# A change to a kernel

A Trainium2 kernel in raw Bass for eight cores. Each change is traced through the code before it is run; then its result is given, and at the end why.

## The inputs

From the reference program:

~~~python
kernel_name = 'mk_seq_postln_d1_jaxref_2048_784d1f'
def setup_inputs(seed: int = 0):
    np.random.seed(seed)
    _w = jnp.asarray
    def _L0_attn_setup():
        import jax, jax.numpy as jnp
        import numpy as np
        NUM_HEADS = 16
        HEAD_DIM = 128
        key = jax.random.key(seed)
        x = jax.random.normal(key, (2, 2048, 2048), dtype=jnp.float32)
        return {'x': x}
    _L0_attn_in = _L0_attn_setup()
    def _L0_ffn_setup():
        import jax, jax.numpy as jnp
        import numpy as np
        from jax import lax
        H = 2048
        I = 1408
        E = 16
        TOP_K = 6
        IS = 2 * I
        def _swiglu(x, w13_, w2_):
            gu = x @ w13_.T
            g, u = jnp.split(gu, 2, axis=-1)
            return jax.nn.silu(g) * u @ w2_.T
        key = jax.random.key(seed)
        ks = jax.random.split(key, 6)
        return {'hidden_states': jax.random.normal(ks[0], (1, 2048, H), jnp.float32), 'gate_w': jax.random.normal(ks[1], (E, H), jnp.float32) * 0.02, 'w13': jax.random.normal(ks[2], (E, 2 * I, H), jnp.float32) * 0.02, 'w2': jax.random.normal(ks[3], (E, H, I), jnp.float32) * 0.02, 'sw13': jax.random.normal(ks[4], (2 * IS, H), jnp.float32) * 0.02, 'sw2': jax.random.normal(ks[5], (H, IS), jnp.float32) * 0.02}
    _L0_ffn_in = _L0_ffn_setup()
    _d = {
        "L0_attn_x": _L0_attn_in["x"],
        "L0_ffn_gate_w": _L0_ffn_in["gate_w"],
        "L0_ffn_w13": _L0_ffn_in["w13"],
        "L0_ffn_w2": _L0_ffn_in["w2"],
        "L0_ffn_sw13": _L0_ffn_in["sw13"],
        "L0_ffn_sw2": _L0_ffn_in["sw2"],
    }
    _x0 = _d["L0_attn_x"]
    _d["L0_attn_x"] = jax.random.normal(jax.random.fold_in(jax.random.key(seed), 1), (4, 2048, 2048), dtype=_x0.dtype)
    del _x0
    return _d
~~~

## The kernel

This version passes the check below. Parts that the changes do not touch are left out, as marked.

~~~python
import numpy as np
import ml_dtypes
import concourse.bass as bass
import concourse.mybir as mybir
from concourse import bacc
from concourse.bass_utils import run_bass_kernel_spmd
F32 = mybir.dt.float32
BF16 = mybir.dt.bfloat16
I32 = mybir.dt.int32
I16 = mybir.dt.int16
U32 = mybir.dt.uint32
U8 = mybir.dt.uint8
AF = mybir.ActivationFunctionType
ALU = mybir.AluOpType
AX = mybir.AxisListType
B = 4
L = 2048
H = 2048
NH = 16
NT = 8
NE = 16
IC = 11
SCALE = 1.0 / float(np.sqrt(128.0))
CBIG = 1.0e30
CAP = 1024
TORD = [0, 4, 1, 5, 2, 6, 3, 7]
N_LIST = [16, 14, 12, 10, 8, 6, 4, 2]
SEQ = [0, 7, 1, 6, 2, 5, 3, 4]
STEPS = 8 * NH
LAG = 6
VW = 130
JORD = [x for i in range(11) for x in (i, 11 + i)]
SJORD = [x for i in range(22) for x in (i, 22 + i)]
def build_program(nc):
    d_xmy = nc.dram_tensor("xmy", [1024, H], F32, kind="ExternalInput").ap()
    d_xv = nc.dram_tensor("xv", [NH, 128, L], F32, kind="ExternalInput").ap()
    d_xk = nc.dram_tensor("xk", [NH, 128, L], F32, kind="ExternalInput").ap()
    d_w13 = nc.dram_tensor("w13t", [NE, 11, 128, 4096], F32, kind="ExternalInput").ap()
    d_sw13 = nc.dram_tensor("sw13t", [22, 128, 4096], F32, kind="ExternalInput").ap()
    d_w2 = nc.dram_tensor("w2t", [NE, 4, 128, IC * 512], F32, kind="ExternalInput").ap()
    d_sw2 = nc.dram_tensor("sw2t", [8, 128, IC * 512], F32, kind="ExternalInput").ap()
    d_gw = nc.dram_tensor("gwt", [16, 128, 16], F32, kind="ExternalInput").ap()
    d_id = nc.dram_tensor("identb", [128, 128], BF16, kind="ExternalInput").ap()
    d_mask = nc.dram_tensor("maskb", [128, 256], BF16, kind="ExternalInput").ap()
    d_one = nc.dram_tensor("onesb", [128, 128], BF16, kind="ExternalInput").ap()
    d_lts = nc.dram_tensor("ltsm", [128, 128], BF16, kind="ExternalInput").ap()
    d_gcon = nc.dram_tensor("gcon", [128, 48], F32, kind="ExternalInput").ap()
    d_tokid = nc.dram_tensor("tokid", [128, 8], I32, kind="ExternalInput").ap()
    d_out = nc.dram_tensor("out", [1024, H], F32, kind="ExternalOutput").ap()
    d_x1 = nc.dram_tensor("x1rows", [1024, H], BF16, kind="Internal").ap()
    d_list = nc.dram_tensor("toklist", [128 * 128, 1], I32, kind="Internal").ap()
    d_ybase = nc.dram_tensor("ybase", [128, NE * 32], F32, kind="ExternalInput").ap()
    d_y = nc.dram_tensor("yrows", [2 * CAP, H], BF16, kind="Internal").ap()
    d_yaddr = nc.dram_tensor("yaddr", [1, NE * 32], I32, kind="Internal").ap()
    y_bytes = d_y.bitcast(U8).rearrange("r c -> (r c)")
    from contextlib import ExitStack
    with ExitStack() as ctx:
        def sb(name, cols, dt):
            return ctx.enter_context(nc.sbuf_tensor(name, [128, cols], dt))
        def sem(name):
            return ctx.enter_context(nc.semaphore(name))
        stream = sb("stream", NT * H, F32)
        xt = sb("xt", NT * H, BF16)
        arena = sb("arena", 25600, BF16)
        wbufs = [sb(f"wb{i}", 4096, BF16) for i in range(4)]
# ... lines 66 to 70 left out
        sgs = [sb("sg0", 512, F32), sb("sg1", 512, F32)]
        comb = sb("comb", NT * 16, F32)
        cidx = sb("cidx", NT * 16, I32)
        tlist = sb("tlist", 128, I32)
        ridx = sb("ridx", NT * 6, I32)
        nreg = sb("nreg", NE * 10, I16)
        gcon = sb("gconb", 48, F32)
        tokid = sb("tokidb", 8, I32)
        stv = sb("stat", 96, F32)
        ps_big = ctx.enter_context(nc.psum_tensor("pb_big", [128, 2048], F32))
        ps_small = ctx.enter_context(nc.psum_tensor("pb_small", [128, 1024], F32))
        pbth = [ctx.enter_context(nc.psum_tensor(f"pbt{i}", [128, 1024], BF16)) for i in "AB"]
        pbs = [ps_big[:, 512 * i:512 * i + 512] for i in range(4)]
        pbs += [ps_small[:, 512 * i:512 * i + 512] for i in range(2)]
        pb4, pb5 = pbs[4], pbs[5]
        s_xin = [sem(f"s_xin{i}") for i in range(NT)]
        s_const = sem("s_const")
        s_constc = sem("s_constc")
# ... lines 89 to 107 left out
        s_cast = sem("s_cast")
        s_x1 = sem("s_x1")
        s_gmm = sem("s_gmm")
        s_gmx = sem("s_gmx")
# ... lines 112 to 124 left out
        s_silu = sem("s_silu")
# ... lines 126 to 131 left out
        s_addr = sem("s_addr")
        s_yz = sem("s_yz")
        s_addrd = sem("s_addrd")
        s_comb = sem("s_comb")
        def ar(off, n):
            return arena[:, off:off + n]
        VB = [xt[:, 2080 * i:2080 * i + 16 * VW] for i in range(3)]
        KTB = [ar(15360 + 2048 * i, 2048) for i in range(2)]
        KIN = [wbufs[i][:].bitcast(F32) for i in range(2)]
        VIN = [wbufs[2 + i][:].bitcast(F32) for i in range(2)]
        IDT, ONE = idb[:], oneb[:]
        def units(i):
            ncols = N_LIST[SEQ[i % 8]] * 128
            return [(0, 1024), (1024, ncols)] if i % 2 == 0 else [(0, ncols)]
        def unit_no(i, u):
            return 3 * (i // 2) + (u if i % 2 == 0 else 2)
        def s_psum(i):
            return ps_big if i % 2 == 0 else ps_small
        def p_buf(i):
            r = i // 2 % 3
            return xt[:, 6240 + 2048 * r:8288 + 2048 * r] if i % 2 == 0 else xt[:, 12384 + 1024 * r:13408 + 1024 * r]
        def pt_buf(i):
            r = i // 2 % 5
            return ar(2048 * r, 2048) if i % 2 == 0 else ar(10240 + 1024 * r, 1024)
        def pt_use(i):
            return 16 * (i // 10 + 1)
        def o_psum(i):
            return pbth[i % 2][:].bitcast(F32)
        def junk(n):
            return ar(16384, H) if n == 0 else ar(0, H)
        XR0, CB0, H0 = 0, 8192, 14336
        ZERO = ar(H0 + 10080, 512)
        GWS = ar(H0 + 11008, 256)
        def scratch(off, cols):
            return ar(H0 + 4096 + 2 * off, 2 * cols).bitcast(F32)
        def st_tile(tt):
            return stream[:, tt * H:(tt + 1) * H]
        def x1r(tt):
            return ar(tt * H, H)
        def xrow(t):
            return ar(XR0 + (t % 4) * H, H)
        def yslot(i):
            return ar(CB0 + i * 512, 512)
        def cbuf(t):
            return ar(CB0 + (t % 3) * H, H)
        def hcol(k, half):
            return ar(H0 + k * 1024 + half * 512, 512)
        def m1_no(e, k):
            return 22 + e * 11 + k
        def m2_bank(n):
            return pbs[n % 6][:, 0:512]
        def turn_after(g, i):
            return 3 * g + i if i < 3 and 3 * g + i < 8 else None
        def m2_no(e, g, i):
            return 64 + e * 32 + g * 8 + i
        def xr_use(e, t):
            return 2 * e + t // 4 + 1
        def cb_use(e, t):
            return (8 * e + t) // 3 + 1
        def cslot(e, t):
            return (8 * e + t) % 3
        with nc.Block() as block:
            @block.sync
            def _(E):
                def load_k(h):
                    if h >= 2:
                        E.wait_ge(s_kcast, h - 1)
                    E.dma_start(out=KIN[h % 2], in_=d_xk[h]).then_inc(s_kin[h % 2], 16)
                def load_v(h):
                    if h >= 2:
                        E.wait_ge(s_vcast, h - 1)
                    E.dma_start(out=VIN[h % 2], in_=d_xv[h]).then_inc(s_vin[h % 2], 16)
                load_k(0)
                load_v(0)
                load_k(1)
                load_v(1)
                for i in range(STEPS):
                    h, idx = divmod(i, 8)
                    ncols = N_LIST[SEQ[idx]] * 128
                    if idx == 0 and h + 2 < NH:
                        load_k(h + 2)
                    elif idx == 4 and h + 2 < NH:
                        load_v(h + 2)
                    E.wait_ge(s_exp, unit_no(i, 1) + 1)
                    if i >= 10:
                        E.wait_ge(s_pv, i - 9)
                    E.dma_start_transpose(out=pt_buf(i)[:, 0:ncols].rearrange("p (k r) -> p k r", r=128),
                                          in_=p_buf(i)[:, 0:ncols]).then_inc(s_pt[i % 10], 16)
                    if h == 0:
                        tt = SEQ[idx]
                        E.dma_start(out=st_tile(tt), in_=d_xmy[tt * 128:(tt + 1) * 128, :]).then_inc(s_xin[tt], 16)
                E.wait_ge(s_fill, 1)
                for a in range(2 * CAP // 128):
                    E.dma_start(out=d_y[a * 128:(a + 1) * 128, :].rearrange("p (k c) -> p k c", c=512),
                                in_=ZERO.unsqueeze(1).to_broadcast([128, 4, 512])).then_inc(s_yz, 16)
                E.dma_start(out=d_list.rearrange("(p c) o -> p (c o)", p=128), in_=tlist[:]
                            ).then_inc(s_filled, 16)
                for idx, tt in enumerate(SEQ):
                    E.wait_ge(s_cast, idx + 1)
                    E.dma_start_transpose(
                        out=xt[:].rearrange("p (hc t) -> p hc t", hc=16)[:, :, tt * 128:(tt + 1) * 128],
                        in_=x1r(tt)).then_inc(s_xt, 16)
                    E.dma_start(out=d_x1[tt * 128:(tt + 1) * 128, :], in_=x1r(tt)).then_inc(s_x1, 16)
                E.wait_ge(s_addr, 1)
                E.dma_start(out=d_yaddr, in_=scratch(1280, 512)[0:1, :].bitcast(I32)).then_inc(s_addrd, 16)
                E.wait_ge(s_ids, 16 * 48)
                E.dma_start(out=tlist[:], in_=d_list.rearrange("(p c) o -> p (c o)", p=128)
                            ).then_inc(s_list, 16)
                E.wait_ge(s_addrd, 16)
                for e in range(NE):
                    if e > 1:
                        E.wait_ge(s_comb, 8 * (e - 1))
                    for g in range(4):
                        n0 = e * 32 + g * 8
                        regs = [E.alloc_register(f"yaddr{n0 + i}") for i in range(8)]
                        E.load(regs, d_yaddr[0:1, n0:n0 + 8])
                        at = [E.snap(r, donate=True) for r in regs]
                        for i in range(8):
                            n = m2_no(e, g, i)
                            rows = y_bytes[bass.ds(at[i], 128 * 2 * H)].rearrange("(p c) -> p c", p=128)
                            E.wait_ge(s_m2ev[n % 2], n // 2 + 1)
                            E.dma_start(out=rows[:, 0:1024], in_=yslot(i).bitcast(U8),
                                        bounds_check="skip_entire_dma").then_inc(s_y[i], 16)
                        for r in regs:
                            E.free_register(r)
                for idx, tt in enumerate(SEQ):
                    E.wait_ge(s_ln, NT + idx + 1)
                    E.dma_start(out=d_out[tt * 128:(tt + 1) * 128, :], in_=st_tile(tt)
                                ).then_inc(s_out, 16)
                E.wait_ge(s_out, 16 * NT)
            @block.gpsimd
            def _(E):
                def cast_k(h):
                    E.wait_ge(s_kin[h % 2], 16 * (h // 2 + 1))
                    if h >= 2:
                        E.wait_ge(s_qk, 12 * (h - 1))
                    E.tensor_copy(KTB[h % 2], KIN[h % 2]).then_inc(s_kcast, 1)
                def cast_v(h):
                    E.wait_ge(s_vin[h % 2], 16 * (h // 2 + 1))
                    if h >= 3:
                        E.wait_ge(s_pv, 8 * (h - 2))
                    E.tensor_copy(VB[h % 3].rearrange("p (kt d) -> p kt d", d=VW)[:, :, 0:128],
                                  VIN[h % 2].rearrange("p (kt d) -> p kt d", d=128)).then_inc(s_vcast, 1)
                def load_w13(j):
                    if j >= 22 + NE * 11:
                        return
                    if j >= 4:
                        E.wait_ge(s_m1u, j - 3)
                    src = d_sw13[j] if j < 22 else d_w13[(j - 22) // 11, (j - 22) % 11]
                    E.dma_start(out=wbufs[j % 4][:], in_=src).then_inc(s_w13[j % 4], 16)
                def load_w2(wj):
                    if wj >= 8 + NE * 4:
                        return
                    if wj >= 2:
                        E.wait_ge(s_m2, 8 * (wj - 1))
                    src = d_sw2[wj] if wj < 8 else d_w2[(wj - 8) // 4, (wj - 8) % 4]
                    E.dma_start(out=wsbufs[wj % 2][:], in_=src).then_inc(s_w2[wj % 2], 16)
                def fetch_rows(e, t):
                    if e >= NE:
                        return
                    if t >= 4:
                        E.wait_ge(s_tr[1], 8 * e + t - 3)
                    elif e > 0:
                        E.wait_ge(s_tr[1], 8 * e + t - 3)
                    E.indirect_dma_start(
                        out=xrow(t), out_offset=None, in_=d_x1,
                        in_offset=bass.IndirectOffsetOnAxis(
                            ap=tlist[:, e * 8 + t:e * 8 + t + 1].bitcast(U32), axis=0),
                        bounds_check=last_row, oob_is_err=False).then_inc(s_xr[t % 4], 16)
                def fetch_y(e, t):
                    if e < 0:
                        return
                    if t == 0:
                        for i in range(8):
                            E.wait_ge(s_y[i], 16 * 4 * (e + 1))
                    if 8 * e + t >= 3:
                        E.wait_ge(s_comb, 8 * e + t - 2)
                    E.indirect_dma_start(
                        out=ar(CB0 + cslot(e, t) * H, H), out_offset=None, in_=d_y,
                        in_offset=bass.IndirectOffsetOnAxis(
                            ap=cidx[:, t * 16 + e:t * 16 + e + 1].bitcast(U32), axis=0),
                        bounds_check=last_y, oob_is_err=False).then_inc(s_cb[cslot(e, t)], 16)
                last_row, last_y, last_id = (E.alloc_register(n) for n in ("last_row", "last_y", "last_id"))
                E.reg_mov(last_row, 1023)
                E.reg_mov(last_y, 2 * CAP - 1)
                E.reg_mov(last_id, 128 * 128 - 1)
                for h in range(NH):
                    cast_k(h)
                    cast_v(h)
                    if h == 1:
                        E.dma_start(out=GWS.rearrange("p (a b) -> p a b", b=16),
                                    in_=d_gw.rearrange("a p b -> p a b")).then_inc(s_gw, 16)
                E.wait_ge(s_kcast, NH)
                E.wait_ge(s_vcast, NH)
                E.wait_ge(s_pv, STEPS)
                for j in range(4):
                    load_w13(j)
                E.wait_ge(s_xt, 16 * NT)
                for wj in range(2):
                    load_w2(wj)
                for j in range(11):
                    load_w13(j + 4)
                    if j == 2:
                        E.wait_ge(s_idx, 1)
                        E.wait_ge(s_filled, 16)
                    if j >= 3:
                        for n in range(6 * (j - 3), 6 * (j - 2)):
                            tt, r = divmod(n, 6)
                            E.indirect_dma_start(
                                out=d_list, out_offset=bass.IndirectOffsetOnAxis(
                                    ap=ridx[:, n:n + 1].bitcast(U32), axis=0),
                                in_=tokid[:, tt:tt + 1], in_offset=None,
                                bounds_check=last_id, oob_is_err=False).then_inc(s_ids, 16)
                for wj in range(4):
                    load_w2(wj + 2)
                for j in range(11, 22):
                    load_w13(j + 4)
                    if j == 13:
                        E.wait_ge(s_list, 16)
                        E.wait_ge(s_x1, 16 * NT)
                        for t in range(4):
                            fetch_rows(0, t)
                for wj in range(4, 8):
                    if wj < 6:
                        for t in ((4, 5, 6), (7,))[wj - 4]:
                            fetch_rows(0, t)
                    load_w2(wj + 2)
                E.wait_ge(s_cbz, 1)
                for e in range(NE):
                    for k in range(11):
                        load_w13(m1_no(e, k) + 4)
                        if k == 1:
                            for t in range(3):
                                fetch_y(e - 1, t)
                        elif 4 <= k <= 8:
                            fetch_y(e - 1, k - 1)
                        if k in (2, 3, 9, 10):
                            fetch_rows(e + 1, {2: 0, 3: 1, 9: 2, 10: 3}[k])
                    for g in range(4):
                        if g < 2:
                            for t in ((4, 5, 6), (7,))[g]:
                                fetch_rows(e + 1, t)
                        load_w2(8 + e * 4 + g + 2)
                for t in range(8):
                    fetch_y(NE - 1, t)
            @block.tensor
            def _(E):
                def scores(i):
                    h, idx = divmod(i, 8)
                    ncols = N_LIST[SEQ[idx]] * 128
                    for u, (lo, hi) in enumerate(units(i)):
                        n = unit_no(i, u)
# ... lines 384 to 393 left out
                def values(i):
                    h, idx = divmod(i, 8)
                    N = N_LIST[SEQ[idx]]
                    E.wait_ge(s_pt[i % 10], pt_use(i))
                    if i >= 2:
                        E.wait_ge(s_pvev, i - 1)
                    for kt in range(N):
                        ins = E.matmul(o_psum(i)[:, 0:129], pt_buf(i)[:, kt * 128:(kt + 1) * 128],
                                       VB[h % 3][:, kt * VW:kt * VW + 129],
                                       start=(kt == 0), stop=(kt == N - 1))
                    ins.then_inc(s_pv, 1)
                E.wait_ge(s_const, 32)
                E.wait_ge(s_fill, 1)
                for i in range(STEPS + LAG):
                    if i < STEPS:
                        h = i // 8
                        if i % 8 == 0:
                            E.wait_ge(s_kcast, h + 1)
                        scores(i)
                    if i >= LAG:
                        h = (i - LAG) // 8
                        if (i - LAG) % 8 == 0:
                            E.wait_ge(s_vcast, h + 1)
                        values(i - LAG)
                E.wait_ge(s_constc, 16 * 5)
                E.wait_ge(s_gw, 16)
                E.wait_ge(s_xt, 16 * NT)
                for hc in range(16):
                    for tt in range(NT):
                        ins = E.matmul(pb4[:, tt * 16:(tt + 1) * 16],
                                       xt[:, hc * 1024 + tt * 128: hc * 1024 + (tt + 1) * 128],
                                       GWS[:, hc * 16:(hc + 1) * 16],
                                       start=(hc == 0 and tt == 0), stop=(hc == 15 and tt == NT - 1),
                                       skip_group_check=True)
                ins.then_inc(s_gmm, 1)
                def positions():
                    mask = ar(H0 + 10752, 128)
                    E.wait_ge(s_msk, 1)
                    E.matmul(pb5[:, 0:128], ltsb[:], mask, start=True, stop=False, skip_group_check=True)
                    for t in range(NT):
                        for t2 in range(t + 1, NT):
                            E.matmul(pb5[:, t2 * 16:(t2 + 1) * 16], ONE, mask[:, t * 16:(t + 1) * 16],
                                     start=False, stop=False, skip_group_check=True)
                    for t in range(NT):
                        ins = E.matmul(pb5[:, 128:144], ONE, mask[:, t * 16:(t + 1) * 16],
                                       start=False, stop=(t == NT - 1), skip_group_check=True)
                    ins.then_inc(s_pos, 1)
                def m1(j, widths):
# ... lines 442 to 469 left out
                def turn_rows(e, t):
                    if e >= NE:
                        return
                    E.wait_ge(s_xr[t % 4], 16 * xr_use(e, t))
                    for b in range(2):
                        if 8 * e + t > 0:
                            E.wait_ge(s_trev[b], 8 * e + t)
                        for q in range(8):
                            hc = 8 * b + q
                            ins = E.transpose(pbth[b][:, q * 128:(q + 1) * 128],
                                              xrow(t)[:, hc * 128:(hc + 1) * 128], IDT)
                        ins.then_inc(s_tr[b], 1)
                def shared_m2(ihalf):
                    E.wait_ge(s_mul, 11 * (ihalf + 1))
                    if ihalf == 0:
                        E.wait_ge(s_idx, 1)
                    for wj in range(4 * ihalf, 4 * ihalf + 4):
                        E.wait_ge(s_w2[wj % 2], 16 * (wj // 2 + 1))
                        for tt in range(NT):
                            m2(wj * 8 + tt, wj, tt, None)
                            if wj >= 4 and turn_after(wj - 4, tt) is not None:
                                turn_rows(0, turn_after(wj - 4, tt))
                    for b in range(2):
                        E.wait_ge(s_m2ev[b], 16 * (ihalf + 1))
# ... lines 494 to 507 left out
                    E.load(count, nreg[0:1, e * 10:(e + 1) * 10])
                    for a, b in ((0, 4), (4, 8), (8, 10)):
                        E.move_shape(mine[a:b], [[(one, count[i]), (one, one), (one, one), (one, one)]
                                                 for i in range(a, b)])
                    for b in range(2):
                        E.wait_ge(s_trev[b], 8 * (e + 1))
                    for k in range(11):
                        m1(m1_no(e, k), mine[0:2])
                    E.wait_ge(s_mul, m1_no(e, 11))
                    for g in range(4):
                        wj = 8 + e * 4 + g
                        E.wait_ge(s_w2[wj % 2], 16 * (wj // 2 + 1))
                        for i, t in enumerate(TORD):
                            m2(m2_no(e, g, i), wj, t, mine[2 + i])
                            if turn_after(g, i) is not None:
                                turn_rows(e + 1, turn_after(g, i))
                    for b in range(2):
                        E.wait_ge(s_m2ev[b], 32 + 16 * (e + 1))
            @block.vector
            def _(E):
                E.memset(tlist[:], 4095)
                E.memset(ZERO, 0.0)
                for i in range(3):
                    E.memset(VB[i].rearrange("p (kt d) -> p kt d", d=VW)[:, :, 128:130], 1.0)
                E.drain().then_inc(s_fill, 1)
                def peak(i):
                    for u, (lo, hi) in enumerate(units(i)):
                        E.wait_ge(s_qk, unit_no(i, u) + 1)
                        c = i % 8 + 16 * u
                        E.reduce_max(stv[:, c:c + 1], s_psum(i)[:, lo:hi], axis=AX.X, negate=True)
                def shift(i):
                    dst, first = stv[:, 8 + i % 8:9 + i % 8], stv[:, i % 8:i % 8 + 1]
                    if i % 2 == 0:
                        ins = E.tensor_scalar(dst, first, stv[:, 16 + i % 8:17 + i % 8], SCALE,
                                              op0=ALU.min, op1=ALU.mult)
                    else:
                        ins = E.tensor_scalar(dst, first, SCALE, None, op0=ALU.mult)
                    ins.then_inc(s_max, 1)
                def total(j):
                    E.wait_ge(s_pv, j + 1)
                    E.reciprocal(stv[:, 24 + j % 8:25 + j % 8], o_psum(j)[:, 128:129])
                def add_out(j):
                    h, idx = divmod(j, 8)
                    s = SEQ[idx]
                    if h == 0:
                        E.wait_ge(s_xin[s], 16)
                    dst = stream[:, s * H + h * 128: s * H + (h + 1) * 128]
                    E.scalar_tensor_tensor(out=dst, in0=o_psum(j)[:, 0:128], scalar=stv[:, 24 + j % 8:25 + j % 8],
                                           in1=dst, op0=ALU.mult, op1=ALU.add).then_inc(s_pvev, 1)
                for i in range(STEPS + LAG + 1):
                    if i < STEPS:
                        peak(i)
                    if i >= LAG + 1:
                        total(i - LAG - 1)
                    E.drain()
                    if i < STEPS:
                        shift(i)
                    if i >= LAG + 1:
                        add_out(i - LAG - 1)
                def ln_sums(n, g):
                    for idx in range(4 * g, 4 * g + 4):
                        E.reduce_sum(stv[:, 32 + idx:33 + idx], st_tile(SEQ[idx]), axis=AX.X)
                def ln_stats(n, g):
                    c = 4 * g
                    E.wait_ge(s_sq, NT * n + 4 * (g + 1))
                    E.drain()
                    mean, var, t = stv[:, 48 + c:52 + c], stv[:, 56 + c:60 + c], stv[:, 64 + c:68 + c]
                    rstd, nb = stv[:, 72 + c:76 + c], stv[:, 80 + c:84 + c]
                    E.tensor_scalar(mean, stv[:, 32 + c:36 + c], 1.0 / H, None, op0=ALU.mult)
                    E.tensor_scalar(var, stv[:, 40 + c:44 + c], 1.0 / H, None, op0=ALU.mult)
                    E.drain()
                    E.tensor_mul(t, mean, mean)
                    E.drain()
                    E.tensor_sub(var, var, t)
                    E.drain()
                    E.tensor_scalar(var, var, 1e-5, None, op0=ALU.add)
                    E.drain().then_inc(s_var, 1)
                    E.wait_ge(s_std, 2 * n + g + 1)
                    E.reciprocal(rstd, stv[:, 88 + c:92 + c])
                    E.drain()
                    E.tensor_mul(t, rstd, rstd)
                    E.drain()
                    E.tensor_mul(t, t, var)
                    E.drain()
                    E.tensor_scalar(t, t, -0.5, 1.5, op0=ALU.mult, op1=ALU.add)
                    E.drain()
                    E.tensor_mul(rstd, rstd, t)
                    E.drain()
                    E.scalar_tensor_tensor(out=nb, in0=mean, scalar=-1.0, in1=rstd, op0=ALU.mult, op1=ALU.mult)
                    E.drain()
                E.drain()
                ln_sums(0, 0)
                ln_sums(0, 1)
                for g in range(2):
                    ln_stats(0, g)
                    for idx in range(4 * g, 4 * g + 4):
                        tt = SEQ[idx]
                        E.tensor_scalar(x1r(tt), st_tile(tt), stv[:, 48 + idx:49 + idx], stv[:, 72 + idx:73 + idx],
                                        op0=ALU.subtract, op1=ALU.mult).then_inc(s_cast, 1)
                def te(ap):
                    return ap.rearrange("p (t e) -> p t e", e=16)
                def over_e(ap):
                    return ap.unsqueeze(2).to_broadcast([128, 8, 16])
                def over_t(ap):
                    return ap.unsqueeze(1).to_broadcast([128, 8, 16])
                lg, ex, mk, cc = (scratch(128 * i, 128) for i in range(4))
                hot, prod = scratch(512, 768), scratch(1280, 768)
                m8, i8f = scratch(2048, 64), scratch(2112, 64)
                i8 = scratch(2176, 64).bitcast(U32)
                ml, tsum, den = scratch(2240, 8), scratch(2248, 8), scratch(2256, 8)
                maskb = ar(H0 + 10752, 128)
                def choose():
                    E.wait_ge(s_gmm, 1)
                    E.reduce_max(ml, te(pb4[:, 0:128]), axis=AX.X)
                    E.drain()
                    E.tensor_tensor(te(lg), te(pb4[:, 0:128]), over_e(ml), op=ALU.subtract)
                    E.drain().then_inc(s_gmx, 1)
                    E.wait_ge(s_gexp, 1)
                    for tt in range(NT):
                        E.max(out=m8[:, tt * 8:(tt + 1) * 8], in_=ex[:, tt * 16:(tt + 1) * 16])
                    E.drain()
                    for tt in range(NT):
                        E.max_index(out=i8[:, tt * 8:(tt + 1) * 8], in_max=m8[:, tt * 8:(tt + 1) * 8],
                                    in_values=ex[:, tt * 16:(tt + 1) * 16])
                    E.drain()
                    E.tensor_copy(i8f, i8)
                    E.drain()
                    E.tensor_tensor(
                        hot.rearrange("p (t r e) -> p t r e", t=8, r=6),
                        i8f.rearrange("p (t r) -> p t r", r=8)[:, :, 0:6].unsqueeze(3).to_broadcast([128, 8, 6, 16]),
                        gcon[:, 0:16].unsqueeze(1).unsqueeze(1).to_broadcast([128, 8, 6, 16]), op=ALU.is_equal)
                    E.drain()
                    E.reduce_sum(te(mk), hot.rearrange("p (t r e) -> p t e r", t=8, r=6), axis=AX.X)
                    E.drain()
                    E.tensor_copy(maskb, mk).then_inc(s_msk, 1)
                    E.tensor_mul(cc, ex, mk)
                    E.reduce_sum(den, te(ex), axis=AX.X)
                    E.drain()
                    E.reduce_sum(tsum, te(cc), axis=AX.X)
                    E.drain()
                    E.scalar_tensor_tensor(out=den, in0=den, scalar=1e-20, in1=tsum, op0=ALU.mult, op1=ALU.add)
                    E.drain()
                    E.reciprocal(den, den)
                    E.drain()
                    E.tensor_tensor(te(comb[:]), te(cc), over_e(den), op=ALU.mult)
# ... lines 653 to 655 left out
                def place():
                    E.wait_ge(s_pos, 1)
                    E.drain()
                    E.tensor_scalar(ridx[:, 0:16], pb5[:, 128:144], 255.0, None, op0=ALU.add)
                    E.tensor_copy(pos, pb5[:, 0:128])
                    E.drain()
                    E.tensor_scalar(ridx[:, 0:16], ridx[:, 0:16], 8, 7, op0=ALU.logical_shift_right,
                                    op1=ALU.logical_shift_left)
                    E.drain()
                    E.tensor_copy(na, ridx[:, 0:16])
                    E.drain()
                    E.tensor_tensor(nb, pb5[:, 128:144], na, op=ALU.subtract)
                    E.tensor_scalar(nd, na, -1.0, 512.0, op0=ALU.mult, op1=ALU.add)
                    E.tensor_tensor(te(ge), te(pos), over_t(na), op=ALU.is_ge)
                    E.drain()
                    E.tensor_tensor(te(ge), te(ge), over_t(nd), op=ALU.mult)
                    E.drain()
                    E.tensor_add(cp, pos, ge)
                    E.drain()
                    E.tensor_copy(cpi, cp)
                    E.tensor_tensor(te(cp), te(cp), over_t(gcon[:, 16:32]), op=ALU.add)
                    E.tensor_scalar(ge, mk, -32768.0, 32768.0, op0=ALU.mult, op1=ALU.add)
                    E.drain()
                    E.tensor_add(cidx[:], cp, ge)
                    E.tensor_scalar(pos.bitcast(I32), cpi, 127, 7, op0=ALU.bitwise_and,
                                    op1=ALU.logical_shift_left)
                    E.drain()
                    E.tensor_scalar(cpi, cpi, 7, None, op0=ALU.logical_shift_right)
                    E.drain()
                    E.tensor_tensor(cp, pos.bitcast(I32), cpi, op=ALU.add)
                    E.drain()
                    E.tensor_tensor(te(cp), te(cp), over_t(gcon[:, 32:48]), op=ALU.add)
                    E.drain()
                    E.tensor_tensor(
                        prod.rearrange("p (t r e) -> p t r e", t=8, r=6),
                        hot.rearrange("p (t r e) -> p t r e", t=8, r=6),
                        te(cp).unsqueeze(2).to_broadcast([128, 8, 6, 16]), op=ALU.mult)
                    E.drain()
                    E.reduce_sum(pos[:, 0:48], prod.rearrange("p (a e) -> p a e", e=16), axis=AX.X)
                    E.drain()
                    E.tensor_copy(ridx[:], pos[:, 0:48])
                    nview = nreg[:].rearrange("p (e i) -> p i e", i=10)
                    for half, cnt in ((0, na), (1, nb)):
                        E.tensor_scalar(nview[:, half, :], cnt, 1.0, None, op0=ALU.max)
                    for i, t in enumerate(TORD):
                        E.tensor_scalar(ge[:, i * 16:(i + 1) * 16], (na, nb)[t // 4], 128.0 * (t % 4), 511.0,
                                        op0=ALU.is_gt, op1=ALU.mult)
                    E.drain()
                    E.tensor_scalar(nview[:, 2:10, :], ge.rearrange("p (i e) -> p i e", e=16), 1.0, None, op0=ALU.add)
                    E.drain().then_inc(s_idx, 1)
                    E.tensor_scalar(ge, ge, 0.0, float(1 << 28), op0=ALU.is_equal, op1=ALU.mult)
                    E.drain()
                    E.tensor_tensor(
                        prod[:, 0:512].bitcast(I32).rearrange("p (e g i) -> p e g i", g=4, i=8),
                        scratch(2440, 512).rearrange("p (e g i) -> p e g i", g=4, i=8),
                        ge.rearrange("p (i e) -> p e i", e=16).unsqueeze(2).to_broadcast([128, 16, 4, 8]), op=ALU.add)
                    E.drain().then_inc(s_addr, 1)
                def mul(j):
                    k = j if j < 11 else (j - 11) % 11
                    E.wait_ge(s_m1u, j + 1)
                    E.wait_ge(s_silu, j + 1)
                    for half in range(2):
                        ins = E.tensor_mul(hcol(k, half), sgs[half][:], pbs[2 + half][:, 0:512])
                    ins.then_inc(s_mul, 1)
                def shared_ev(wj):
                    q, hb = divmod(wj, 2)
                    for tt in range(NT):
                        n = wj * 8 + tt
                        c0 = tt * H + (q % 2) * 1024 + hb * 512
                        dst = stream[:, c0:c0 + 512]
                        E.wait_ge(s_m2, n + 1)
                        E.scalar_tensor_tensor(out=dst, in0=m2_bank(n), scalar=1.0, in1=dst,
                                               op0=ALU.mult, op1=ALU.add).then_inc(s_m2ev[n % 2], 1)
                        if wj >= 4 and turn_after(wj - 4, tt) is not None:
                            turned(0, turn_after(wj - 4, tt))
                def turned(e, t):
                    if e >= NE:
                        return
                    E.wait_ge(s_tr[0], 8 * e + t + 1)
                    E.tensor_copy(xt[:].rearrange("p (hc c) -> p hc c", hc=16)[:, 0:8, t * 128:(t + 1) * 128],
                                  pbth[0][:].rearrange("p (a b) -> p a b", a=8)).then_inc(s_trev[0], 1)
                def combine(e, t):
                    if e < 0:
                        return
                    E.wait_ge(s_cb[cslot(e, t)], 16 * cb_use(e, t))
                    E.scalar_tensor_tensor(out=st_tile(t), in0=ar(CB0 + cslot(e, t) * H, H),
                                           scalar=comb[:, t * 16 + e:t * 16 + e + 1], in1=st_tile(t),
                                           op0=ALU.mult, op1=ALU.add).then_inc(s_comb, 1)
                E.wait_ge(s_ln, NT)
                choose()
                E.wait_ge(s_yz, 16 * (2 * CAP // 128))
                mul(0)
                place()
                for j in range(1, 11):
                    if j == 4:
                        E.wait_ge(s_addrd, 16)
                    mul(j)
                for wj in range(4):
                    shared_ev(wj)
                E.wait_ge(s_x1, 16 * NT)
                E.memset(ar(CB0, 3 * H), 0.0).then_inc(s_cbz, 1)
                for j in range(11, 22):
                    mul(j)
                for wj in range(4, 8):
                    shared_ev(wj)
                E.drain()
                for e in range(NE):
                    for k in range(11):
                        mul(m1_no(e, k))
                        if 3 <= k:
                            combine(e - 1, k - 3)
                    if e > 0:
                        E.wait_ge(s_comb, 8 * e)
                    for g in range(4):
                        for i in range(8):
                            n = m2_no(e, g, i)
                            if n % 2 == 0:
                                E.wait_ge(s_m2, n + 1)
                                if e * 4 + g > 0:
                                    E.wait_ge(s_y[i], 16 * (e * 4 + g))
                                E.tensor_copy(yslot(i), m2_bank(n)).then_inc(s_m2ev[0], 1)
                            if turn_after(g, i) is not None:
                                turned(e + 1, turn_after(g, i))
                for t in range(8):
                    combine(NE - 1, t)
                E.drain()
                ln_sums(1, 0)
                ln_sums(1, 1)
                for g in range(2):
                    ln_stats(1, g)
                    for idx in range(4 * g, 4 * g + 4):
                        tt = SEQ[idx]
                        E.tensor_scalar(st_tile(tt), st_tile(tt), stv[:, 48 + idx:49 + idx], stv[:, 72 + idx:73 + idx],
                                        op0=ALU.subtract, op1=ALU.mult).then_inc(s_ln, 1)
            @block.scalar
            def _(E):
                for dst, src in ((IDT, d_id), (maskb[:], d_mask)):
                    E.dma_start(out=dst, in_=src).then_inc(s_const, 16)
                for dst, src in ((ONE, d_one), (ltsb[:], d_lts), (gcon[:], d_gcon), (tokid[:], d_tokid),
                                 (scratch(2440, 512), d_ybase)):
                    E.dma_start(out=dst, in_=src).then_inc(s_constc, 16)
                for i in range(STEPS):
                    E.wait_ge(s_max, i + 1)
                    if i >= 6:
                        E.wait_ge(s_pt[(i - 6) % 10], pt_use(i - 6))
                    for lo, hi in units(i):
                        E.activation(p_buf(i)[:, lo:hi], s_psum(i)[:, lo:hi], AF.Exp,
                                     bias=stv[:, 8 + i % 8:9 + i % 8], scale=SCALE).then_inc(s_exp, 1)
                def ln_squares(n):
                    for idx, tt in enumerate(SEQ):
                        if n == 0:
                            E.wait_ge(s_pvev, 8 * (NH - 1) + idx + 1)
                        else:
                            E.wait_ge(s_comb, 8 * (NE - 1) + tt + 1)
                        if idx > 0:
                            E.wait_ge(s_sq, NT * n + idx)
                        E.activation(junk(n), st_tile(tt), AF.Square, accum_out=stv[:, 40 + idx:41 + idx]
                                     ).then_inc(s_sq, 1)
                def ln_std(n, g):
                    E.wait_ge(s_var, 2 * n + g + 1)
                    E.activation(stv[:, 88 + 4 * g:92 + 4 * g], stv[:, 56 + 4 * g:60 + 4 * g], AF.Sqrt
                                 ).then_inc(s_std, 1)
                ln_squares(0)
                for idx, tt in enumerate(SEQ):
                    if idx % 4 == 0:
                        ln_std(0, idx // 4)
                    E.wait_ge(s_cast, idx + 1)
                    E.activation(st_tile(tt), st_tile(tt), AF.Identity, bias=stv[:, 80 + idx:81 + idx],
                                 scale=stv[:, 72 + idx:73 + idx]).then_inc(s_ln, 1)
                E.wait_ge(s_gmx, 1)
                E.activation(scratch(128, 128), scratch(0, 128), AF.Exp).then_inc(s_gexp, 1)
                def silu(j):
                    E.wait_ge(s_m1g, j + 1)
                    if j > 0:
                        E.wait_ge(s_mul, j)
                    for half in range(2):
                        ins = E.activation(sgs[half][:], pbs[half][:, 0:512], AF.Silu)
                    ins.then_inc(s_silu, 1)
                def turned(e, t):
                    if e >= NE:
                        return
                    E.wait_ge(s_tr[1], 8 * e + t + 1)
                    E.activation(xt[:].rearrange("p (hc c) -> p hc c", hc=16)[:, 8:16, t * 128:(t + 1) * 128],
                                 pbth[1][:].rearrange("p (a b) -> p a b", a=8), AF.Copy).then_inc(s_trev[1], 1)
# ... lines 840 to 863 left out
def _host_prep(L0_ffn_gate_w, L0_ffn_w13, L0_ffn_w2, L0_ffn_sw13, L0_ffn_sw2):
# ... lines 865 to 889 left out
    ee = np.arange(16, dtype=np.float32)
    gcon = np.broadcast_to(np.concatenate([ee, ee % 2 * CAP, ee * 8])[None, :], (128, 48)).copy()
    tokid = np.ascontiguousarray(np.arange(1024, dtype=np.int32).reshape(8, 128).T)
    e, g, i = np.meshgrid(np.arange(16), np.arange(4), np.arange(8), indexing="ij")
    yb = (e % 2 * CAP + np.array(TORD)[i] * 128) * (2 * H) + g * 1024
    ybase = np.broadcast_to(yb.reshape(1, -1).astype(np.float32), (128, 512)).copy()
    return (w13t, sw13t, w2t, sw2t, gwt, identb, onesb, masks,
            lts, gcon, tokid, ybase)
def _row_tiles(role):
    return [(N_LIST[s] - 1 - role) for s in range(8)]
# ... lines 900 to 938 left out
~~~

## The check

Each version is built for the chip and then run in the instruction-level simulator with its race detector on. The run must end, and the outputs must be finite and agree with the reference within bounds. A version can fail by a data race, a semaphore race, a deadlock, NaN or inf, wrong values, a read of memory that it has not written, or a refusal by the build. The simulator fills memory that was never written with NaN and refuses most reads of bytes that still belong to an earlier tile. The race detector takes semaphore waits and drains, with what follows from them, as order. Queue order serves between TensorE's matmuls and transposes, except in the row-tile case below; on another engine it does not order a compute instruction's write after an earlier compute instruction's read, whatever the distance. It also counts as data races, when nothing orders them, two engines on one PSUM bank and 32-partition quadrant, reads included; two matmuls from different row tiles of one tiling mode into one bank and quadrant; and two Pool instructions in which different Q7 cores both read or both write the same 16 partitions, the cores being counted from each operand's start partition. A wait on an engine's compute instruction covers its earlier compute instructions. Most reads of SBUF or PSUM bytes last written under another tensor's name are refused, padding included.

## Change 1, to the kernel above

~~~diff
--- before.py
+++ after.py
@@ -231,6 +231,7 @@
                     E.dma_start_transpose(
                         out=xt[:].rearrange("p (hc t) -> p hc t", hc=16)[:, :, tt * 128:(tt + 1) * 128],
                         in_=x1r(tt)).then_inc(s_xt, 16)
+                for tt in SEQ:
                     E.dma_start(out=d_x1[tt * 128:(tt + 1) * 128, :], in_=x1r(tt)).then_inc(s_x1, 16)
                 E.wait_ge(s_addr, 1)
                 E.dma_start(out=d_yaddr, in_=scratch(1280, 512)[0:1, :].bitcast(I32)).then_inc(s_addrd, 16)
@@ -324,9 +325,11 @@
                 E.wait_ge(s_kcast, NH)
                 E.wait_ge(s_vcast, NH)
                 E.wait_ge(s_pv, STEPS)
-                for j in range(4):
+                for j in range(2):
                     load_w13(j)
                 E.wait_ge(s_xt, 16 * NT)
+                for j in range(2, 4):
+                    load_w13(j)
                 for wj in range(2):
                     load_w2(wj)
                 for j in range(11):
@@ -554,6 +557,8 @@
                     dst = stream[:, s * H + h * 128: s * H + (h + 1) * 128]
                     E.scalar_tensor_tensor(out=dst, in0=o_psum(j)[:, 0:128], scalar=stv[:, 24 + j % 8:25 + j % 8],
                                            in1=dst, op0=ALU.mult, op1=ALU.add).then_inc(s_pvev, 1)
+                def ln_sum(idx):
+                    E.reduce_sum(stv[:, 32 + idx:33 + idx], st_tile(SEQ[idx]), axis=AX.X)
                 for i in range(STEPS + LAG + 1):
                     if i < STEPS:
                         peak(i)
@@ -564,9 +569,9 @@
                         shift(i)
                     if i >= LAG + 1:
                         add_out(i - LAG - 1)
-                def ln_sums(n, g):
-                    for idx in range(4 * g, 4 * g + 4):
-                        E.reduce_sum(stv[:, 32 + idx:33 + idx], st_tile(SEQ[idx]), axis=AX.X)
+                    if i - LAG - 1 >= STEPS - 8:
+                        E.drain()
+                        ln_sum(i - LAG - 1 - (STEPS - 8))
                 def ln_stats(n, g):
                     c = 4 * g
                     E.wait_ge(s_sq, NT * n + 4 * (g + 1))
@@ -595,9 +600,6 @@
                     E.drain()
                     E.scalar_tensor_tensor(out=nb, in0=mean, scalar=-1.0, in1=rstd, op0=ALU.mult, op1=ALU.mult)
                     E.drain()
-                E.drain()
-                ln_sums(0, 0)
-                ln_sums(0, 1)
                 for g in range(2):
                     ln_stats(0, g)
                     for idx in range(4 * g, 4 * g + 4):
@@ -779,8 +781,8 @@
                 for t in range(8):
                     combine(NE - 1, t)
                 E.drain()
-                ln_sums(1, 0)
-                ln_sums(1, 1)
+                for idx in range(8):
+                    ln_sum(idx)
                 for g in range(2):
                     ln_stats(1, g)
                     for idx in range(4 * g, 4 * g + 4):
~~~

### Trace

1. The diff, in order.
- Sync: the store `d_x1[...] <- x1r(tt)` (s_x1) leaves the transpose loop and becomes its own loop after all eight transposes (s_xt).
- Pool: `load_w13(0)` and `load_w13(1)` stay before the `s_xt` wait, and 2 and 3 move behind it (wbufs[2], wbufs[3], s_w13[2], s_w13[3]).
- Vector: `ln_sum(idx)` is new. It writes stv column 32+idx from st_tile(SEQ[idx]).
- Vector: the attention loop gets a drain and an `ln_sum` in its last eight trips. `ln_sums` is removed.
- Vector: the drain and the two `ln_sums(0, g)` calls after attention are removed.
- Vector: the second norm calls `ln_sum` eight times.

2. Do the ln_sum trips cover the right tiles? The loop runs i = 0..134. With LAG = 6 the condition is i-7 >= 120, so i = 127 gives idx 0, i = 130 gives idx 3 and i = 134 gives idx 7. add_out(120) has h=15, idx=0, s=SEQ[0]=0, which is the last head added to tile 0. add_out(127) has s=SEQ[7]=4. Each tile is therefore complete when it is summed. `E.drain()` stands between add_out and the sum, which orders the read after the write.

3. Does a stv column clash? Attention uses 0..7 and 16..23 (peak), 8..15 (shift) and 24..31 (total). ln_sum writes 32..39. The scalar engine's accumulator writes go to 40..47. The sets are disjoint. ln_stats opens with `E.wait_ge(s_sq, ...)` and `E.drain()` before reading 32+c, so the removed drain is not missed there. Scalar Square reads st_tile while ln_sum reads it, and neither writes it. The Identity activation that writes st_tile waits for s_cast, a later Vector instruction, which covers the sums.

4. Second norm: combine(15, t) is followed by `E.drain()`, then eight sums with the same columns and tiles as before. The earlier readers of 32..39 in ln_stats(0, g) were followed by many drains. Nothing is open here.

5. Pool: can the moved loads block anything? The wait on s_xt = 128 depends on the Sync transposes, on s_cast and on Vector norm work, none of which needs wbufs 2 or 3. `load_w13` for j<4 has no wait. s_w13[2] receives j=2, then 6 and so on, in the old order. VIN[0] and VIN[1] in wbufs[2] and wbufs[3] were last read by cast_v, covered by `E.wait_ge(s_vcast, NH)`. The next load_w13(4) still follows 0..3. No cycle and no new overlap appear.

6. Sync: who needs the stores through s_x1? Pool waits `s_x1, 16 * NT` at j == 13 before fetch_rows reads d_x1 and writes xrow (arena 0..8191). Vector waits for it before `memset(ar(CB0, 3 * H), 0.0)` (8192..14335). Those two waits count all eight stores, so their order of issue is immaterial there.

7. x1r spans arena 0..16383, while H0 = 14336. Which stored rows lie above 14336? x1r(7) = ar(14336, 2048), columns 14336..16383. hcol(0, 0) and hcol(0, 1) cover 14336..15359, and hcol(1, *) covers 15360..16383. So `mul(0)` and `mul(1)` write all of x1r(7). The question is what holds these writes until the store of tile 7 has read its source.

8. Vector order: choose(), then `E.wait_ge(s_yz, 16 * (2 * CAP // 128))`, mul(0), place(), and mul(1). The wait on s_x1 comes after mul(10) and shared_ev(0..3). mul(0) itself waits s_m1u >= 1 and s_silu >= 1. These come from TensorE and ScalarE, and TensorE waited s_xt >= 128 before the gate matmuls. s_yz and s_filled belong to DMAs issued before the transposes. s_addrd, from a DMA after the stores, is awaited only at j == 4.

9. Before the change: SEQ[1] = 7, so the tile 7 store was issued second, followed by the transposes of tiles 1, 6, 2, 5, 3, 4 on the same queue. The s_xt = 128 wait included six DMAs issued later than that store. The Trainium skill's DMA page says completion is not FIFO per issuing engine, but that the semaphore increment is a strongly ordered write landing after every earlier write from that SDMA engine. Both the store and the transposes use many engines, so a full later count carried some order over the earlier store.

10. After the change: all eight transposes come first, and the tile 7 store is the second in the loop after them. s_xt reaching 128 says nothing of a DMA issued after it. TensorE may then run gate matmuls and m1(0), ScalarE silu(0), Vector choose() and mul(0), with the store of x1r(7) still reading 14336..16383. The only waits that name the stores, or anything later on that queue, are s_x1 (after mul(10)) and s_addrd (j == 4). s_addr, on which the yaddr DMA depends, is raised by place(), itself after mul(0).

11. Could an omitted line close it? Parts of the tensor code (m1, the shared phase) and three lines between choose() and place() are left out. The three lines stand where names pos, na, nb, nd, ge, cp, cpi must be bound. No printed line before mul(0) waits on s_x1, and the explicit Vector wait ahead of the memset would have little purpose if an earlier one existed. The verdict rests on the printed lines.

12. Do other scratch writes touch tile 7? scratch(0, ...) starts at H0+4096 = 18432 and the mask at 25088, both above 16384. Only the hcol writes collide.

13. Weighing: the sums and the weight loads close. The moved stores leave a Vector write in mul(0) and mul(1) against a DMA read of the same arena columns, with no semaphore path between them. It needs no unlucky timing for a detector that goes by ordering. Data may well be right in practice, since choose() is long, so the expected first failure is the race report.

Verdict before the run: it fails with a data race (chance of passing: 12 in 100).

### Result

The version failed with a data race.

~~~text
RaceCondition: Single-core race (core 0)
WRITE(arena) without proper synchronization with prior op READ(arena) that updates s_x1 to 32, but this WRITE only waited on s_x1 >= 0. The prior op is SDMA packets on HWDGE queue of SP (qSPDynamicHW) engines 0,1,2,3,4,5,6,7,8,9,10,11,12,13,14,15 (#194 on engine 0).
Prior Instruction I-529 :  SP DMACopy out=[dt.bfloat16@x1rows_set+1835008:[[2048, 128], [1, 2048]]] in=[dt.bfloat16@arena_set+14336:[[25600, 128], [1, 2048]]] queue=qSPDynamicHW mode=Copy oob_is_err=True cce_op=AluOpType.bypass single_packet=False ant_dge_precooked=True  update:S[s_x1]+=16
Current Instruction I-29217 : DVE TensorTensor wait:S[s_silu]>=1 out=[dt.bfloat16@arena_set+14336:[[25600, 128], [1, 512]]] in=[dt.float32@sg0_set:[[512, 128], [1, 512]], dt.float32@pb_big_set+1024:[[2048, 128], [1, 512]]] op=AluOpType.mult 
~~~

## Trying a fix

Step 10 found this fault: the prior op, I-529 with s_x1 to 32, is tile 7's store; the current op, I-29217 at arena+14336, is mul(0)'s first half. Since all eight stores share s_x1, only 128 proves it landed, so Vector must wait for 128 before mul(0).

~~~diff
--- before.py
+++ after.py
@@ -747,4 +747,5 @@
                 choose()
                 E.wait_ge(s_yz, 16 * (2 * CAP // 128))
+                E.wait_ge(s_x1, 16 * NT)
                 mul(0)
                 place()
~~~

The full count of s_x1 orders all eight source reads before mul(0), and queue order of the Vector waits carries this to mul(1). The stores need only s_cast counts raised before choose(), and Sync issues them before it waits for s_addr, so no cycle arises. The later s_x1 wait stays and is harmless. The moved weight loads and sums look ordered; a fault in unprinted lines is the remaining risk. Chance of passing: 93 in 100.

The patched version passed the check.

The run confirms that one added wait, `E.wait_ge(s_x1, 16 * NT)`, cures the fault with the whole change kept; the patched version was not run on a chip. It gives up the overlap of `mul(0)`, and of the Vector work behind it, with the stores. A semaphore for tile 7's store alone would ask less order (not run). "The stores need only s_cast counts" is too narrow: Sync first passes `s_fill` and its attention waits, all met by then.

## Why change 1 failed

The deciding rule comes from the order of packets within one ring: when a later packet completes, an earlier one has finished its read, so a later DMA's full count covers that read in the rings it uses. Six transposes issued after tile 7's store probably protected these lines, through TensorE's `s_xt` wait. The change issues every transpose before that store, so `s_xt` no longer counts one behind it. The message does not name this lost cover.

A chip could be harmed too: the architecture page of the Trainium skill calls unsynchronised access to one memory a real hazard. Tile 7's rows in `d_x1` could hold activations if the store ran late (not run).

The trace in hindsight. The forecast before the first run was right, and steps 7 to 10 decided it. Step 10 has a false sentence: "The only waits that name the stores, or anything later on that queue, are s_x1 (after mul(10)) and s_addrd (j == 4)". Pool also waits for `s_x1` at `j == 13`, Sync waits for `s_addrd` too, and `s_list`, `s_y` and `s_out` belong to later Sync DMAs and are waited on as well. None stands before `mul(0)`, so the finding holds.

Step 11 could not read the left-out lines and leaned on a guess about the purpose of Vector's wait; "this WRITE only waited on s_x1 >= 0" settles it.

To carry over. When DMAs on one queue are reordered, list each one whose source buffer is later reused, and check whether the wait guarding the reuse counted a DMA issued after it; if so, that cover is lost once no counted DMA comes after it in its rings, and a wait on its own full count, or some other order, must take its place.
